# A change to a kernel

A Trainium2 kernel in raw Bass. Each change is traced through the code before it is run; then its result is given, and at the end why.

## The inputs

From the reference program:

~~~python
kernel_name = 'mk_cond_seq_d4_seqx_r8_6bc75e'
~~~

The reference program's inputs, by name, type and shape:

~~~text
x: float32 [16, 128, 128]
cond_1024: float32 [16, 128]
mask_BxSxSx11_ik0: int32 [16, 128, 128, 11]
mask_Bx1xSxS_ff0: float32 [16, 1, 128, 128]
L0_cond_ln_g: float32 [128]
L0_cond_ln_b: float32 [128]
L0_cond_Wg: float32 [128, 128]
L0_cond_bg: float32 [128]
L0_cond_Wb: float32 [128, 128]
L0_cond_bb: float32 [128]
L0_cond_Wqkv: float32 [384, 128]
L0_cond_bqkv: float32 [384]
L0_cond_Wp: float32 [128, 128]
L0_cond_bp: float32 [128]
L0_cond_W1: float32 [512, 128]
L0_cond_b1: float32 [512]
L0_cond_W2: float32 [128, 512]
L0_cond_b2: float32 [128]
L1_cond_W_self: float32 [128, 256]
L1_cond_b_self: float32 [128]
L1_cond_w_bias: float32 [11]
L1_cond_b_bias: float32 []
L1_cond_Wq: float32 [2, 128, 128]
L1_cond_bq: float32 [2, 128]
L1_cond_Wk: float32 [2, 128, 128]
L1_cond_bk: float32 [2, 128]
L1_cond_Wout: float32 [2, 16, 8, 128]
L1_cond_bout: float32 [2, 128]
L2_cond_ln_w: float32 [128]
L2_cond_ln_b: float32 [128]
L2_cond_cond_w: float32 [128, 256]
L2_cond_cond_b: float32 [256]
L2_cond_proj_in_w: float32 [128, 4096]
L2_cond_attn_proj_w: float32 [1024, 128]
L2_cond_attn_proj_b: float32 [128]
L2_cond_ff_proj_w: float32 [512, 128]
L2_cond_ff_proj_b: float32 [128]
L3_cond_w_proj: float32 [256, 128]
L3_cond_b_proj: float32 [256]
L3_cond_rms_weight: float32 [128]
~~~

## The kernel

This version passes the check below. Parts that the changes do not touch are left out, as marked.

~~~python
from contextlib import ExitStack
import concourse.bass as bass
from concourse import mybir
F32 = mybir.dt.float32
F32R = mybir.dt.float32r
BF16 = mybir.dt.bfloat16
I32 = mybir.dt.int32
ALU = mybir.AluOpType
ACT = mybir.ActivationFunctionType
AX = mybir.AxisListType.X
NB, S, D = 16, 128, 128
# ... lines 12 to 17 stand in the diff
NC0 = H0 // G
NG, NL = 20, 11
HC = 6
NC1 = 3
H1P = HC * NC1
GM = 4
# ... lines 24 to 27 left out
EPS = 1e-5
NEG = -9000000000000000.0
BIG_ROUND = 12582912.0
# ... lines 31 to 41 left out
BC_COLS, BC_N = columns(("bv0", D), ("bp0", D), ("b_self", D), ("bout", 2 * D), ("attn_b", D), ("ff_b", D),
                        ("w_bias", NL), ("b_bias", 1))
COL_COLS, COL_N = columns(("bq1", 2), ("bk1", 2), ("part_q", 1), ("part_k", 1))
CST_COLS, CST_N = columns(("ident", P), ("bd_k", H0 * NG), ("bd_v", NC1 * HC * HD0), ("cos", ROT), ("sin", ROT), ("sel4", NC0), ("sel8", H2 // 2))
def need(engine, sem, value):
    if isinstance(value, int) and value <= 0:
        return
    engine.wait_ge(sem, value)
def slots(engine, slot, first, last, total):
    for t in range(first):
        slot(t, t % 2)
    with engine.Fori(first // 2, last // 2) as i:
        for u in range(2):
            slot(2 * i + u, u)
    for t in range(last, total):
        slot(t, t % 2)
def one(b):
    return slice(b, b + 1) if isinstance(b, int) else bass.ds(b, 1)
def live(b):
    return not isinstance(b, int) or 0 <= b < NB
def build(nc, x, cond_t, cond_r, w0, bias_qk0, w1, wc, rows, bc, cols, cst_d, adj, w2, attn_w, ff_w, mask, mask_t, out,
          upto=3, dump=None):
    ctx = ExitStack()
    with ctx:
        def sb(name, shape, dt=F32, where=ctx):
            return where.enter_context(nc.sbuf_tensor(name, shape, dt))
        def sem(name):
            return ctx.enter_context(nc.semaphore(name))
        bank = [ctx.enter_context(nc.psum_tensor(f"bank{i}", [P, 512], F32)) for i in range(8)]
        X = sb("X", [P, NB, D])
        bc_sb = sb("bc_sb", [P, BC_N])
        cols_sb = sb("cols_sb", [P, COL_N])
        cst_sb = sb("cst_sb", [P, CST_N])
        carrier = sb("carrier", [P, 1])
        identB = sb("identB", [P, P], BF16)
        sel0 = sb("sel0", [P, NC0, P], BF16)
        eps_c = sb("eps_c", [P, 1])
        neg_half = sb("neg_half", [P, NB])
        AB0T = sb("AB0T", [P, 2, NB])
        AB2T = sb("AB2T", [P, 2, NB])
# ... lines 82 to 90 left out
        def cst(name):
            a, b = CST_COLS[name]
            return cst_sb[:, a:b]
        ident = cst("ident")
# ... lines 95 to 102 left out
        sel12 = sb("sel12", [3 * NC0, NC0, S], BF16, l0)
        mean0 = sb("mean0", [P, NB, 2], F32, l0)
        rstd0 = sb("rstd0", [P, NB], F32, l0)
# ... lines 106 to 140 left out
        cabs = sb("cabs", [NB, D], F32, raw)
        wabs = sb("wabs", [P, 2 * D], F32, raw)
        onesP = sb("onesP", [P, P], F32, raw)
        sb2 = sb("sb2", [NB, 2 * D], F32, raw)
        R2 = sb("R2", [NB, 2 * D], F32, raw)
        R3 = sb("R3", [NB, 2 * D], F32, raw)
        emb3 = sb("emb3", [NB, 2 * D], F32, raw)
        cq = sb("cq", [NB, D], F32, raw)
        cq_s = sb("cq_s", [NB, 3], F32, raw)
        wq = sb("wq", [P, 2 * D], F32, raw)
        wq_s = sb("wq_s", [P, 3], F32, raw)
        cqT = sb("cqT", [P, NB], F32, raw)
        condT = sb("condT", [P, NB], F32, raw)
        condR = sb("condR", [NB, D], F32, raw)
# ... lines 155 to 158 left out
        st_all = sb("st_all", [P, NB, 6], F32, raw)
        raw.close()
        Bc = sb("Bc", [P, NB, 2, NG], F32, l1)
        xs = sb("xs", [P, D], F32, l1)
# ... lines 163 to 173 left out
        VW = sb("VW", [HC * NG, 2, 2, H1P, HD0 + 1], F32, l1)
        aff = sb("aff", [P, 2, H0 * NG], F32, l1)
        mx1 = sb("mx1", [P, 2, H0], F32, l1)
        ex1 = sb("ex1", [P, 2, H1P * NG], F32, l1)
        exT = sb("exT", [HC * NG, 2, NC1 * S], F32, l1)
# ... lines 179 to 225 left out
        scr3 = nc.dram_tensor("scr3", (NB, 2 * D), F32, kind="Internal").ap()
# ... lines 227 to 230 left out
        def row(name):
            a, b = ROW_COLS[name]
            return rows_sb[:, a:b]
        def w0c(name):
            a, b = W0_COLS[name]
            return w0_sb[:, a:b]
        def wcc(name):
# ... lines 238 to 247 stand in the diff
        d_out = sem("d_out")
        s_qp, s_qpr, d_scr1, d_qp = sem("s_qp"), sem("s_qpr"), sem("d_scr1"), sem("d_qp")
        d_adj = sem("d_adj")
        d_w2, d_wo, d_mask, d_scr3, d_ab3 = sem("d_w2"), sem("d_wo"), sem("d_mask"), sem("d_scr3"), sem("d_ab3")
        s_act = sem("s_act")
        s_q = sem("s_q")
        s_p = sem("s_p")
        s_cqT, s_R2, s_R2T, s_R3 = sem("s_cqT"), sem("s_R2"), sem("s_R2T"), sem("s_R3")
# ... lines 256 to 273 left out
        a_at = sem("a_at")
# ... lines 275 to 278 left out
        a_h1 = sem("a_h1")
# ... lines 280 to 292 left out
        b_xs = sem("b_xs")
        b_rs = sem("b_rs")
        b_nz = sem("b_nz")
        b_cp = sem("b_cp")
        b_xT = sem("b_xT")
# ... lines 298 to 301 left out
        b_sTs = sem("b_sTs")
# ... lines 303 to 312 left out
        b_ex = sem("b_ex")
        b_eT = sem("b_eT")
        b_eTs = sem("b_eTs")
        b_PV = sem("b_PV")
# ... lines 317 to 367 left out
        def _(sp):
            sp.dma_start(condT[:, :], cond_t).then_inc(d_cond, 16)
# ... lines 370 to 383 stand in the diff
            sp.wait_ge(s_R0, 3)
            sp.dma_start(scr0, R0[:, :]).then_inc(d_scr0, 16)
            sp.wait_ge(d_scr0, 16)
            sp.dma_start(AB0[:, :, :], scr0.rearrange("(o b) d -> o b d", o=1).to_broadcast([P, NB, 2 * D]))\
                .then_inc(d_ab0, 16)
            sp.dma_start(w1_sb[:, :], w1).then_inc(d_w1, 16)
# ... lines 390 to 398 left out
            sp.dma_start(QP1[:, :, :], scr1.rearrange("(o b) d -> o b d", o=1).to_broadcast([P, NB, D]))\
                .then_inc(d_qp, 16)
            if upto == 0:
# ... lines 402 to 415 stand in the diff
                    .then_inc(d_ab3, 16)
                sp.dma_start(maskN[:, :, :], mask.rearrange("b q k -> q b k")).then_inc(d_mask, 16)
                sp.dma_start(maskT[:, :, :], mask_t.rearrange("b k q -> k b q")).then_inc(d_mask, 16)
                sp.wait_ge(c_out, 1)
                if upto == 2:
                    sp.wait_ge(c_out, NB)
                    sp.dma_start(out.rearrange("b t d -> t b d"), X[:, :, :]).then_inc(d_out, 16)
                    sp.wait_ge(d_out, 16)
                else:
                    with sp.Fori(0, NB) as b:
                        sp.wait_ge(c_out, b + 1)
                        sp.dma_start(out[bass.ds(b, 1), :, :].rearrange("b t d -> t b d"), X[:, bass.ds(b, 1), :])\
                            .then_inc(d_out, 16)
                    sp.wait_ge(d_out, 16 * NB)
            if upto == 1:
                sp.wait_ge(b_x2, NB)
                sp.dma_start(out.rearrange("b t d -> t b d"), X[:, :, :]).then_inc(d_out, 16)
                sp.wait_ge(d_out, 16)
        @block.tensor
        def _(pe):
            def busy(n, into):
                for _ in range(n):
                    pe.matmul(into[:, :], identB[:, :], sel0[:, :, :].rearrange("p c s -> p (c s)"), start=True,
                              stop=True)
            pe.wait_ge(d_cond, 64)
            pe.matmul(bank[7][0:NB, 0:2 * D], condT[:, :], wcc("gb"), start=True, stop=True).then_inc(s_gb0, 1)
            pe.matmul(bank[5][0:NB, 0:D], condT[:, :], wcc("self_q"), start=True, stop=True).then_inc(s_qp, 1)
# ... lines 443 to 457 stand in the diff
            def l0_slot(t, u):
                g, f, e = t, t - 1, t - 2
                front, att, end = live(g), live(f), live(e)
# ... lines 461 to 463 left out
                def scores(r):
# ... lines 465 to 470 left out
                    for c in range(NC0):
                        w = wide(c)
                        last = pe.matmul(bank[3 + r % 3][:, c * S:w * S], pack[rows_r, v, 0, c, :],
# ... lines 474 to 476 left out
                def scores_t(r):
# ... lines 478 to 482 left out
                    for c in range(NC0):
# ... lines 484 to 486 left out
                        last = pe.matmul(dst[:, c * S:(c + 1) * S], sel0[32 * r:32 * r + 8, c, :], mT0[32 * r:32 * r + 8, :],
                                         start=False, stop=True)
                    last.then_inc(a_ST, 1)
                def values(r):
# ... lines 491 to 494 left out
                    for c in range(NC0):
                        n = G * r + c
                        w = min(n + 4, H0)
                        last = pe.matmul(bank[6][:, n * VW0:w * VW0], P0[:, r % 2, c * S:(c + 1) * S],
# ... lines 499 to 504 left out
                def project(n, c):
                    last = pe.matmul(bank[1 + n][:, c * S:(c + 1) * S], w0c("qk"[n])[:, c * P:(c + 1) * P],
# ... lines 507 to 527 left out
                if end:
                    if isinstance(e, int) and e == 0:
                        pe.wait_ge(d_w1, 16)
# ... lines 531 to 536 left out
                    for c in range(NC0):
                        project(0, c)
# ... lines 539 to 544 stand in the diff
                    pe.matmul(bank[7][:, 128:256], nm0[:, :], identB[:, :], start=True, stop=True)\
                        .then_inc(a_mT, 1)
# ... lines 547 to 549 left out
                if att:
# ... lines 551 to 553 left out
                if att:
# ... lines 555 to 557 left out
                if att:
                    values(0)
                if front:
                    project(1, 3)
# ... lines 562 to 584 stand in the diff
            pe.wait_ge(g_bc, 4)
            for n in range(NB // GM):
                last = pe.transpose(bank[1][:, n * GM * NG:(n + 1) * GM * NG],
                                    vb1[:, GM * n:GM * (n + 1), :].rearrange("p a c -> p (a c)"),
                                    ident[0:GM * NG, 0:GM * NG])
# ... lines 590 to 595 stand in the diff
                def weighted(d):
                    need(pe, b_eTs, 2 * e + 1 + d)
                    if d == 0:
                        need(pe, b_VW, e + 1)
# ... lines 600 to 614 stand in the diff
                        need(pe, b_kbd, 2 * a + 1 + d)
# ... lines 616 to 621 stand in the diff
                    for d in range(2):
                        pe.matmul(bank[1][:, 256 + NG * d:256 + NG * (d + 1)], w1c("k")[:, d * D:(d + 1) * D],
                                  selfT[:, v, 0:NG], start=True, stop=True)
                    for d in range(2):
                        last = pe.matmul(bank[1][:, d * S:(d + 1) * S], w1c("q")[:, d * D:(d + 1) * D],
# ... lines 627 to 648 stand in the diff
                              w1c("out"), start=True, stop=True).then_inc(b_kv, 1)
            slots(pe, l1_slot, 4, NB, NB + 3)
# ... lines 651 to 655 left out
            def l2_slot(t, u):
                g, f, a = t, t - 1, t - 2
                lead, front, att = live(g), live(f), live(a)
                v = 1 - u
                def project(j):
# ... lines 661 to 672 left out
                    if j < 6:
# ... lines 674 to 677 left out
                        last = pe.matmul(dst[:, :], uTl[:, v, :], w2h[:, cs], start=False, stop=True)
                    else:
                        c0 = FF if j == 6 else 0
                        for c in range(FF // P):
                            last = pe.matmul(dst[:, c * S:(c + 1) * S], w_ff[:, c0 + c * P:c0 + (c + 1) * P],
                                             uT2[:, v, :], start=True, stop=True)
                    last.then_inc(c_pj, 1)
                def turn(j):
# ... lines 686 to 690 left out
                    for c in range(4):
                        last = pe.transpose(bank[3][:, c * S:(c + 1) * S], qkt[:, j % 2, c * P:(c + 1) * P], ident)
                    last.then_inc(c_T, 1)
                def rough(r):
# ... lines 695 to 699 left out
                    for c in range(4):
                        last = pe.matmul(bank[7][:, c * S:(c + 1) * S], qkB[h0:h0 + 64, 0, c0 + c, :],
                                         qkB[h0:h0 + 64, 1, c0 + c, :], start=True, stop=True)
                    last.then_inc(c_G, 1)
                def scores_t(r):
# ... lines 705 to 710 left out
                    for c in range(4):
# ... lines 712 to 714 left out
                        last = pe.matmul(dst, sel2[h0:h0 + 24, c0 + c, :], mT2[h0:h0 + 24, :],
                                         start=False, stop=True)
                    last.then_inc(c_ST, 1)
                def values(r):
# ... lines 719 to 723 left out
                    for c in range(4):
                        last = pe.matmul(bank[6][:, c * (HD2 + 1):(c + 1) * (HD2 + 1)],
# ... lines 726 to 792 left out
                if att:
# ... lines 794 to 797 left out
                    for c in range(FF // P):
                        last = pe.matmul(bank[0][:, 384:512], ffT[:, u, c, :], w_fo[:, c, :], start=False,
# ... lines 800 to 807 left out
            slots(pe, l2_slot, 4, NB, NB + 2)
        @block.vector
        def _(dve):
            dve.wait_ge(s_gb0, 1)
            dve.wait_ge(d_cond, 64)
            dve.tensor_tensor(gb0[:, :], bank[7][0:NB, 0:2 * D], row("gb0"), ALU.add).then_inc(s_R0, 1)
            dve.wait_ge(s_R0, 1)
            dve.tensor_tensor(R0[:, D:2 * D], gb0[:, 0:D], row("ln_b0"), ALU.mult).then_inc(s_R0, 1)
            dve.tensor_tensor(R0[:, 0:D], gb0[:, 0:D], row("ln_g0"), ALU.mult)
            dve.wait_ge(s_R0, 2)
# ... lines 818 to 830 stand in the diff
                dve.tensor_copy(bqk_part[:, n, :], rest).then_inc(s_bq, 1)
                if n < 2:
                    dve.wait_ge(s_bq, 2 * n + 1)
# ... lines 834 to 839 stand in the diff
                instruction.then_inc(s_q, 1)
# ... lines 841 to 852 stand in the diff
                def maxima(r):
# ... lines 854 to 856 left out
                    dve.tensor_reduce(m0[:, r, :], bank[3 + r % 3][:, :].rearrange("p (c k) -> p c k", c=NC0),
                                      AX, ALU.max).then_inc(a_max, 1)
                def packed(n):
                    need(dve, a_rnd, 2 * g + 1 + n)
                    need(dve, a_ST, NC0 * (g - 1))
                    dve.tensor_tensor(pack[:, u, n, :, :].rearrange("p c s -> p (c s)"), bank[1 + n][:, :],
                                      rnd[:, n, :], ALU.subtract).then_inc(a_pack, 1)
# ... lines 864 to 901 left out
                if live(e):
                    need(dve, a_h1, e + 1)
                    dve.bn_stats(st0[:, :], h1[:, u, :]).then_inc(a_bn, 1)
                if live(e):
# ... lines 906 to 908 left out
                    dve.bn_aggr(mv0[:, u, :], st0[:, :]).then_inc(a_bn, 1)
                if live(e):
                    for n, (flt, lab, cnt, vb) in enumerate(((labF0, lab0, cnt0, vb0), (labF1, lab1, cnt1, vb1))):
                        need(dve, g_flt, 2 * e + 1 + n)
                        dve.tensor_reduce(cnt[:, e, :], flt[:, :].rearrange("p (m l) -> p m l", l=NL),
                                          AX, ALU.add).then_inc(g_cnt, 1)
                        need(dve, g_lab, 2 * e + 1 + n)
# ... lines 916 to 924 stand in the diff
                    dve.reciprocal(rc0[:, :], O[:, :, HD0]).then_inc(a_rc, 1)
                    need(dve, a_rc, f + 1)
                    need(dve, a_atT, f)
                    dve.scalar_tensor_tensor(out=at0[:, :].rearrange("p (h d) -> p h d", h=H0), in0=O[:, :, 0:HD0],
# ... lines 929 to 974 stand in the diff
            dve.wait_ge(g_cnt, 2 * NB)
            dve.wait_ge(g_vb, 2 * NB)
            for cnt, vb in ((cnt0, vb0), (cnt1, vb1)):
                dve.tensor_scalar(cnt[:, :, :], cnt[:, :, :], 0.0, NEG, ALU.is_le, ALU.mult).then_inc(g_bc, 1)
# ... lines 979 to 988 left out
            dve.wait_ge(g_bc, 6)
# ... lines 990 to 995 stand in the diff
                def affinity(d):
                    need(dve, b_S, 2 * a + 1 + d)
                    need(dve, b_ex, 2 * a - 1 + d)
                    dve.scalar_tensor_tensor(
                        out=aff[:, d, :].rearrange("p (h m) -> p h m", m=NG),
                        in0=bank[3 + d][:, 0:H0 * NG].rearrange("p (h m) -> p h m", m=NG), scalar=1.0 / HD0 ** 0.5,
                        in1=Bc[:, a, d, :].unsqueeze(1).to_broadcast([P, H0, NG]), op0=ALU.mult, op1=ALU.add)\
                        .then_inc(b_aff, 1)
                def maximum(d):
                    need(dve, b_aff, 2 * a + 1 + d)
# ... lines 1006 to 1014 stand in the diff
                    need(dve, b_xs, g + 1)
                    dve.tensor_reduce(rsum[:, :], xs[:, :], AX, ALU.add).then_inc(b_rs, 1)
                if live(a):
                    maximum(0)
                if live(g):
                    need(dve, b_rs, g + 1)
# ... lines 1021 to 1023 left out
                if live(g):
                    need(dve, b_nz, g + 1)
                    need(dve, b_self, g)
                    dve.scalar_tensor_tensor(out=cpart[:, :], in0=QP1[:, g, :], scalar=nz[:, :], in1=bcv("b_self"),
                                             op0=ALU.mult, op1=ALU.add).then_inc(b_cp, 1)
                if live(a):
                    maximum(1)
                if live(g):
                    need(dve, b_sf, g + 1)
                    need(dve, b_cp, g + 1)
                    need(dve, b_sB, g)
# ... lines 1035 to 1040 stand in the diff
                if live(e):
                    need(dve, b_rc, e + 1)
                    dve.tensor_tensor(on1[:, :, :].rearrange("p e (h d) -> p e h d", h=H0), O[:, :, :, 0:HD0],
                                      rc1[:, :, :].unsqueeze(3).to_broadcast([P, 2, H0, HD0]), ALU.mult)\
# ... lines 1045 to 1050 left out
                if live(f):
                    need(dve, b_kv, f + 1)
                    need(dve, b_PV, 2 * (f - 1))
                    dve.tensor_tensor(VW[:, v, :, :, 0:HD0],
                                      bank[2][0:HC * NG, 0:288].rearrange("p (e h d) -> p e h d", e=2, d=HD0),
                                      cst("bd_v")[0:HC * NG, :].rearrange("p (h d) -> p h d", d=HD0).unsqueeze(1)
                                      .to_broadcast([HC * NG, 2, H1P, HD0]), ALU.mult).then_inc(b_VW, 1)
                if live(e):
# ... lines 1059 to 1065 stand in the diff
            dve.wait_ge(e_l, NB)
            dve.memset(nm2[:, :], 0.0).then_inc(c_const, 1)
            dve.tensor_tensor(bsum2[:, :], bcv("attn_b"), bcv("ff_b"), ALU.add).then_inc(c_const, 1)
            inv_s = 1.41421 / 2.0 ** 0.5
            def l2_slot(t, u):
                g, f, a, e = t, t - 1, t - 2, t - 3
                lead, front, att, tail = live(g), live(f), live(a), live(e)
                v = 1 - u
                def masked(r):
                    need(dve, c_ST, 4 * a + r + 1)
                    need(dve, c_PV, 4 * a + r - 1)
                    dve.tensor_tensor(P2[:, r % 2, :].rearrange("p (h q) -> p h q", h=G),
                                      bank[4 + r % 2][:, :].rearrange("p (h q) -> p h q", h=G),
                                      maskT[:, one(a), :].to_broadcast([P, G, S]), ALU.add).then_inc(c_SM, 1)
# ... lines 1080 to 1089 left out
                def rotate(j):
# ... lines 1091 to 1096 left out
                    for n in range(2):
                        x0, x1 = (1 - n) * ROT // 2, n * ROT // 2
                        last = dve.tensor_tensor(rsin[:, :, x1:x1 + ROT // 2], src[:, :, x0:x0 + ROT // 2],
# ... lines 1100 to 1198 left out
                if front:
# ... lines 1200 to 1216 left out
                    dve.tensor_tensor(mr2[:, 1, :, :], mr2[:, 0, :, :], parts[:, :, 8:16], ALU.subtract)\
# ... lines 1218 to 1220 left out
                if tail:
                    need(dve, c_y, e + 1)
                    dve.tensor_tensor(X[:, e, :], y3[:, :], AB3[:, e, D:2 * D], ALU.add).then_inc(c_out, 1)
            slots(dve, l2_slot, 4, NB, NB + 3)
        @block.scalar
        def _(act):
            act.wait_ge(d_cond, 64)
# ... lines 1228 to 1239 stand in the diff
                    need(act, a_ST, NC0 * f + r + 1)
                    need(act, a_PV, NC0 * f + r - 1)
                    act.activation(P0[:, r % 2, :], bank[3 + (r + 1) % 3][:, :], ACT.Exp).then_inc(a_P, 1)
                def rounded(n):
# ... lines 1244 to 1246 left out
                    act.activation(rnd[:, n, :], bank[1 + n][:, :], ACT.Copy, scale=cols_sb[:, c0:c0 + 1])\
# ... lines 1248 to 1278 left out
            slots(act, l0_slot, 4, NB - 2, NB + 2)
            if upto < 1:
                return
            def l1_slot(t, u):
                g, f, a, e = t, t - 1, t - 2, t - 3
                v = 1 - u
                def exps(d):
                    need(act, b_sub, 2 * a + 1 + d)
                    need(act, b_eT, 2 * a - 1 + d)
                    act.activation(ex1[:, d, 0:H0 * NG], aff[:, d, :], ACT.Exp).then_inc(b_ex, 1)
                if live(g):
# ... lines 1290 to 1295 stand in the diff
                    need(act, b_kbd, 2 * f)
                    for d in range(2):
                        c0 = COL_COLS["bk1"][0] + d
                        act.activation(kT1[:, d, :], bank[1][:, 256 + NG * d:256 + NG * (d + 1)], ACT.Identity,
                                       bias=cols_sb[:, c0:c0 + 1]).then_inc(b_kT, 1)
                    for d in range(2):
# ... lines 1302 to 1312 stand in the diff
                if live(g):
                    cs = bass.ds(g * W2P, W2P)
                    act.activation(w2h[:, cs], w2raw[:, cs], ACT.Copy).then_inc(e_h, 1)
                    need(act, b_sT, g + 1)
                    need(act, b_q, g - 1)
                    act.activation(selfT[:, u, :], bank[0][:, 256:384], ACT.Copy).then_inc(b_sTs, 1)
                    act.activation(selfR[:, u, :, :],
                                   bank[0][:, 256:256 + NG].unsqueeze(1).to_broadcast([P, HC, NG]), ACT.Copy)\
                        .then_inc(b_sTs, 1)
            act.wait_ge(d_w2, 16)
            slots(act, l1_slot, 4, NB, NB + 3)
# ... lines 1324 to 1327 left out
            def l2_slot(t, u):
                g, f, a, e = t, t - 1, t - 2, t - 3
                lead, front, att, tail = live(g), live(f), live(a), live(e)
# ... lines 1331 to 1397 left out
                if att:
                    results(1)
                    need(act, c_tab, a)
                    act.activation(tab[:, :], eps_c[:, :], ACT.Exp).then_inc(c_tab, 1)
                if front:
                    need(act, c_mT, f + 1)
                    need(act, c_ST, 4 * f)
                    act.activation(mT2[:, :], bank[7][:, 0:128], ACT.Copy).then_inc(c_mTs, 1)
            slots(act, l2_slot, 4, NB, NB + 3)
        @block.gpsimd
        def _(pool):
            pool.memset(onesP[:, :], 1.0).then_inc(s_one, 1)
            pool.memset(eps_c[:, :], EPS).then_inc(s_const, 1)
            pool.memset(neg_half[:, :], -0.5).then_inc(s_const, 1)
            pool.memset(nm0[:, :], 0.0).then_inc(s_const, 1)
            for n in range(2):
# ... lines 1414 to 1429 stand in the diff
                if live(e):
                    need(pool, a_h1, e)
                    pool.tensor_tensor(xb0[:, :], X[:, e, :], bcv("bp0"), ALU.add).then_inc(a_xb, 1)
                if live(e):
                    for n, (flt, lab, parts, m) in enumerate(((labF0, lab0, P, NG), (labF1, lab1, GM * NG, GN))):
                        need(pool, g_flt, 2 * e + 1 + n)
                        need(pool, g_vb, 2 * e - 1 + n)
                        pool.tensor_tensor(lab[:, :].rearrange("p (m l) -> p m l", l=NL),
                                           flt[:, :].rearrange("p (m l) -> p m l", l=NL),
                                           w_lab[0:parts, :].unsqueeze(1).to_broadcast([parts, m, NL]),
                                           ALU.mult).then_inc(g_lab, 1)
                if live(e):
                    need(pool, a_bn, 2 * e + 2)
                    pool.tensor_tensor(ve0[:, :], mv0[:, u, 1:2], eps_c[:, :], ALU.add).then_inc(a_ve, 1)
# ... lines 1444 to 1458 left out
            def l1_slot(t, u):
# ... lines 1460 to 1491 left out
            def l2_slot(t, u):
                g, f, a, e = t, t - 1, t - 2, t - 3
                lead, front, att, tail = live(g), live(f), live(a), live(e)
# ... lines 1495 to 1530 left out
    (wq, bq), (wk, bk), (wv, bv) = (per_head(t) for t in range(3))
# ... lines 1532 to 1546 left out
    bc = np.concatenate([placed(bv).reshape(-1)] + [g[k].reshape(-1) for k in (
        "L0_cond_bp", "L1_cond_b_self", "L1_cond_bout", "L2_cond_attn_proj_b", "L2_cond_ff_proj_b",
        "L1_cond_w_bias", "L1_cond_b_bias")])[None]
    part = np.arange(P) % 32 // HD0
    part_q, part_k = np.array([0, 1, 0, 1], np.float32)[part], np.array([0, 0, 1, 1], np.float32)[part]
    cols = np.stack([*g["L1_cond_bq"], *g["L1_cond_bk"], part_q, part_k], axis=1)
# ... lines 1553 to 1557 left out
    cst = np.concatenate([np.eye(P, dtype=np.float32), bd_k, np.tile(bd_v, (1, NC1)), cos, cos, -sin, sin,
                          (np.arange(P)[:, None] % NC0 == np.arange(NC0)[None]).astype(np.float32),
                          (np.arange(P)[:, None] % 8 == np.arange(8)[None]).astype(np.float32)], axis=1)
# ... lines 1561 to 1582 left out
~~~

## The check

Each version is built for the chip and then run in the instruction-level simulator with its race detector on. The run must end, and the outputs must be finite and agree with the reference within bounds. A version can fail by a data race, a semaphore race, a deadlock, NaN or inf, wrong values, a read of memory that it has not written, or a refusal by the build. The simulator fills memory that was never written with NaN and refuses most reads of bytes that still belong to an earlier tile. The race detector takes semaphore waits and drains, with what follows from them, as order. Queue order serves between TensorE's matmuls and transposes, except in the row-tile case below; on another engine it does not order a compute instruction's write after an earlier compute instruction's read, whatever the distance. It also counts as data races, when nothing orders them, two engines on one PSUM bank and 32-partition quadrant, reads included; two matmuls from different row tiles of one tiling mode into one bank and quadrant; and two Pool instructions in which different Q7 cores both read or both write the same 16 partitions, the cores being counted from each operand's start partition. A wait on an engine's compute instruction covers its earlier compute instructions. Most reads of SBUF or PSUM bytes last written under another tensor's name are refused, padding included.

## Change 1, to the kernel above

~~~diff
--- before.py
+++ after.py
@@ -12,6 +12,9 @@
 P = 128
 H0, HD0 = 16, 8
 WARM = 12
+START = 12
+DRAIN = 8
+FILL = 4
 BUSY = 4
 VW0 = 32
 G = 4
@@ -238,10 +241,10 @@
             a, b = WC_COLS[name]
             return wc_sb[:, a:b]
         d_x = [sem(f"d_x{n}") for n in range(4)]
-        d_cond, d_w0, d_bc, d_w1 = sem("d_cond"), sem("d_w0"), sem("d_bc"), sem("d_w1")
+        d_cond, d_cst, d_w0, d_bc, d_w1 = sem("d_cond"), sem("d_cst"), sem("d_w0"), sem("d_bc"), sem("d_w1")
         d_scr0, d_ab0, d_bqk = sem("d_scr0"), sem("d_ab0"), sem("d_bqk")
         s_const = sem("s_const")
-        s_idr = sem("s_idr")
+        s_sel = sem("s_sel")
         s_gb0, s_R0, s_R0T, s_AB0T = sem("s_gb0"), sem("s_R0"), sem("s_R0T"), sem("s_AB0T")
         s_st, s_mean0, s_ve, s_rstd0 = sem("s_st"), sem("s_mean0"), sem("s_ve"), sem("s_rstd0")
         s_bq = sem("s_bq")
@@ -370,14 +373,15 @@
             sp.dma_start(condR[:, :], cond_r).then_inc(d_cond, 16)
             sp.dma_start(wc_sb[:, :], wc).then_inc(d_cond, 16)
             sp.dma_start(rows_sb[:, :], rows.to_broadcast([NB, ROW_N])).then_inc(d_cond, 16)
-            sp.dma_start(cst_sb[:, :], cst_d).then_inc(d_bc, 16)
+            sp.dma_start(cst_sb[:, :], cst_d).then_inc(d_cst, 16)
             sp.dma_start(w0_sb[:, :], w0).then_inc(d_w0, 16)
             sp.dma_start(bqk_raw[:, :], bias_qk0).then_inc(d_w0, 16)
             x_tok = x.rearrange("b t d -> t b d")
             for n in range(4):
                 sp.dma_start(X[:, 4 * n:4 * n + 4, :], x_tok[:, 4 * n:4 * n + 4, :]).then_inc(d_x[n], 16)
-            sp.dma_start(bc_sb[:, :], bc.to_broadcast([P, BC_N])).then_inc(d_bc, 16)
-            sp.dma_start(cols_sb[:, :], cols).then_inc(d_bc, 16)
+                if n == 0:
+                    sp.dma_start(bc_sb[:, :], bc.to_broadcast([P, BC_N])).then_inc(d_bc, 16)
+                    sp.dma_start(cols_sb[:, :], cols).then_inc(d_bc, 16)
             sp.wait_ge(s_bq, 5)
             for n in range(3):
                 sp.dma_start(bqk[NC0 * n:NC0 * (n + 1), :], bqk_part[:, n, :]).then_inc(d_bqk, 16)
@@ -402,14 +406,14 @@
                 sp.wait_ge(a_x1, NB)
                 sp.dma_start(out.rearrange("b t d -> t b d"), X[:, :, :]).then_inc(d_out, 16)
                 sp.wait_ge(d_out, 16)
-            sp.wait_ge(s_R3, 2)
-            sp.dma_start(scr3, R3[:, :]).then_inc(d_scr3, 16)
-            sp.wait_ge(d_scr3, 16)
             n2 = 3 * H2 * HD2
             sp.dma_start(w2raw[:, :], w2[:, 0:n2]).then_inc(d_w2, 16)
             sp.dma_start(w_ff[:, :], w2[:, n2:n2 + 2 * FF]).then_inc(d_wo, 16)
             sp.dma_start(w_at[:, :, :], attn_w.rearrange("(c p) n -> p c n", p=P)).then_inc(d_wo, 16)
             sp.dma_start(w_fo[:, :, :], ff_w.rearrange("(c p) n -> p c n", p=P)).then_inc(d_wo, 16)
+            sp.wait_ge(s_R3, 2)
+            sp.dma_start(scr3, R3[:, :]).then_inc(d_scr3, 16)
+            sp.wait_ge(d_scr3, 16)
             if upto >= 2:
                 sp.wait_ge(b_x2, NB)
                 sp.dma_start(AB3[:, :, :], scr3.rearrange("(o b) d -> o b d", o=1).to_broadcast([P, NB, 2 * D]))\
@@ -443,15 +447,15 @@
             pe.wait_ge(s_act, 1)
             pe.matmul(bank[4][0:NB, 0:2 * D], siluT[:, :], wcc("sb"), start=True, stop=True).then_inc(s_p, 1)
             pe.wait_ge(s_R0, 3)
-            pe.wait_ge(d_bc, 48)
+            pe.wait_ge(d_cst, 16)
             for n in range(2):
                 last = pe.transpose(bank[6][:, n * NB:(n + 1) * NB], R0[:, n * D:(n + 1) * D], ident[0:NB, 0:NB])
             last.then_inc(s_R0T, 1)
+            pe.wait_ge(s_sel, 3)
+            busy(START, bank[2])
             pe.wait_ge(s_one, 1)
             pe.wait_ge(s_q, 1)
             pe.matmul(bank[3][:, 0:1], onesP[:, :], wq_s[:, 0:1], start=True, stop=True).then_inc(s_p, 1)
-            pe.wait_ge(s_const, 7)
-            pe.wait_ge(s_idr, 1)
             pe.wait_ge(d_w0, 32)
             pe.wait_ge(d_bqk, 48)
             pe.wait_ge(s_AB0T, 1)
@@ -539,6 +543,8 @@
                 if front:
                     need(pe, a_pack, 2 * g)
                     busy(BUSY, bank[2])
+                elif att:
+                    busy(DRAIN, bank[2])
                 if att:
                     need(pe, a_nm, 2 * f + 2)
                     need(pe, a_V, min(g + 1, NB) if isinstance(g, int) else g + 1)
@@ -562,23 +568,29 @@
                 if att:
                     scores_t(2)
                     values(1)
+                    if isinstance(g, int) and g == 2:
+                        pe.wait_ge(a_h1, 1)
+                        pe.wait_ge(s_q, 16)
+                        pe.wait_ge(s_R2, 3)
+                        pe.transpose(bank[0][:, 0:NB], cq[:, :], ident[0:NB, 0:NB]).then_inc(s_p, 1)
+                        for n in range(2):
+                            last = pe.transpose(bank[0][:, (n + 1) * NB:(n + 2) * NB], R2[:, n * D:(n + 1) * D],
+                                                ident[0:NB, 0:NB])
+                        last.then_inc(s_R2T, 1)
+                    if isinstance(g, int) and g == 3:
+                        pe.wait_ge(a_h1, 2)
+                        pe.matmul(bank[0][0:NB, 0:2 * D], cqT[:, :], wq[:, :], start=True, stop=True).then_inc(s_p, 1)
                     scores_t(3)
                     values(2)
                     values(3)
                 if isinstance(g, int) and g == 0:
-                    second_setup()
-            def second_setup():
-                pe.wait_ge(s_q, 16)
-                pe.transpose(bank[5][:, 0:NB], cq[:, :], ident[0:NB, 0:NB]).then_inc(s_p, 1)
-                pe.wait_ge(s_R2, 3)
-                for n in range(2):
-                    last = pe.transpose(bank[4][:, n * NB:(n + 1) * NB], R2[:, n * D:(n + 1) * D], ident[0:NB, 0:NB])
-                last.then_inc(s_R2T, 1)
-                pe.wait_ge(s_cqT, 1)
-                pe.matmul(bank[3][0:NB, 0:2 * D], cqT[:, :], wq[:, :], start=True, stop=True).then_inc(s_p, 1)
-                busy(WARM, bank[6])
-                pe.wait_ge(s_cqT, 2)
-                pe.wait_ge(s_R3, 2)
+                    pe.wait_ge(s_q, 2)
+                    pe.wait_ge(s_R2, 1)
+                    busy(WARM, bank[6])
+                if isinstance(g, int) and g == 2:
+                    pe.wait_ge(s_cqT, 2)
+                if isinstance(g, int) and g == 3:
+                    pe.wait_ge(s_R3, 1)
             slots(pe, l0_slot, 4, NB - 2, NB + 2)
             if upto < 1:
                 return
@@ -590,6 +602,7 @@
             last.then_inc(g_bcT, 1)
             pe.wait_ge(g_bc, 5)
             pe.wait_ge(a_h1, NB)
+            pe.wait_ge(a_at, NB)
             def l1_slot(t, u):
                 g, f, a, e = t, t - 1, t - 2, t - 3
                 v = 1 - u
@@ -600,15 +613,12 @@
                         need(pe, b_on, e)
                     w = HC * (HD0 + 1)
                     for c in range(NC1):
-                        last = pe.matmul(bank[7][:, (NC1 * d + c) * w:(NC1 * d + c + 1) * w],
+                        n = min(c + 2, NC1)
+                        last = pe.matmul(bank[7][:, (NC1 * d + c) * w:(NC1 * d + n) * w],
                                          exT[:, d, c * S:(c + 1) * S],
-                                         VW[:, v, d, c * HC:(c + 1) * HC, :].rearrange("p h d -> p (h d)"),
+                                         VW[:, v, d, c * HC:n * HC, :].rearrange("p h d -> p (h d)"),
                                          start=True, stop=True)
                     last.then_inc(b_PV, 1)
-                if live(g):
-                    need(pe, b_xs, g + 1)
-                    need(pe, b_sTs, 2 * g)
-                    pe.transpose(bank[0][:, 0:S], xs[:, :], ident).then_inc(b_xT, 1)
                 if live(a):
                     for d in range(2):
                         need(pe, b_qs, 2 * a + 2)
@@ -616,6 +626,18 @@
                         need(pe, b_aff, 2 * a - 1 + d)
                         pe.matmul(bank[3 + d][:, 0:H0 * NG], qT1[:, u, d, :], kbd[:, u, d, :], start=True,
                                   stop=True).then_inc(b_S, 1)
+                if live(g):
+                    need(pe, b_xs, g + 1)
+                    need(pe, b_sTs, 2 * g)
+                    pe.transpose(bank[0][:, 0:S], xs[:, :], ident).then_inc(b_xT, 1)
+                if live(e):
+                    for d in range(2):
+                        need(pe, b_ex, 2 * e + 1 + d)
+                        need(pe, b_eTs, 2 * e - 1 + d)
+                        for c in range(NC1):
+                            last = pe.transpose(bank[5 + d][0:HC * NG, c * S:(c + 1) * S],
+                                                ex1[:, d, c * HC * NG:(c + 1) * HC * NG], ident)
+                        last.then_inc(b_eT, 1)
                 if live(f):
                     need(pe, b_sTs, 2 * f + 2)
                     need(pe, b_qs, 2 * f)
@@ -627,22 +649,16 @@
                                          selfT[:, v, :], start=True, stop=True)
                     last.then_inc(b_q, 1)
                 if live(g):
+                    if not live(e):
+                        busy(FILL, bank[6])
                     need(pe, b_xTs, g + 1)
                     pe.matmul(bank[0][:, 128:256], xT1[:, :], w1c("self"), start=True, stop=True).then_inc(b_sf, 1)
                 if live(e):
-                    for d in range(2):
-                        need(pe, b_ex, 2 * e + 1 + d)
-                        need(pe, b_eTs, 2 * e - 1 + d)
-                        for c in range(NC1):
-                            last = pe.transpose(bank[5 + d][0:HC * NG, c * S:(c + 1) * S],
-                                                ex1[:, d, c * HC * NG:(c + 1) * HC * NG], ident)
-                        last.then_inc(b_eT, 1)
+                    weighted(0)
+                    weighted(1)
                 if live(g):
                     need(pe, b_self, g + 1)
                     pe.transpose(bank[0][:, 256:384], selfTok[:, :], ident).then_inc(b_sT, 1)
-                if live(e):
-                    weighted(0)
-                    weighted(1)
                 if live(f):
                     need(pe, b_VW, f)
                     pe.matmul(bank[2][0:HC * NG, 0:288], selfR[:, v, :, :].rearrange("p r m -> p (r m)"),
@@ -818,13 +834,6 @@
             dve.tensor_tensor(R0[:, D:2 * D], R0[:, D:2 * D], gb0[:, D:2 * D], ALU.add).then_inc(s_R0, 1)
             dve.wait_ge(s_qp, 1)
             dve.tensor_copy(qp_r[:, :], bank[5][0:NB, 0:D]).then_inc(s_qpr, 1)
-            for b in range(NB):
-                if b % 4 == 0:
-                    dve.wait_ge(d_x[b // 4], 16)
-                dve.bn_stats(st_all[:, b, :], X[:, b, :]).then_inc(s_st, 1)
-            for b in range(NB):
-                dve.wait_ge(s_st, b + 1)
-                dve.bn_aggr(mean0[:, b, :], st_all[:, b, :]).then_inc(s_mean0, 1)
             dve.wait_ge(d_w0, 32)
             rest = bqk_raw[:, :]
             for n in range(3):
@@ -834,6 +843,10 @@
                     dve.tensor_tensor(bqk_rest[:, n, :], rest, bqk_part[:, n, :], ALU.subtract).then_inc(s_bq, 1)
                     dve.wait_ge(s_bq, 2 * n + 2)
                     rest = bqk_rest[:, n, :]
+            dve.wait_ge(d_x[0], 16)
+            dve.bn_stats(st_all[:, 0, :], X[:, 0, :]).then_inc(s_st, 1)
+            dve.wait_ge(s_st, 1)
+            dve.bn_aggr(mean0[:, 0, :], st_all[:, 0, :]).then_inc(s_mean0, 1)
             steps = iter(range(1, 100))
             def step(instruction):
                 k = next(steps)
@@ -841,12 +854,50 @@
                 dve.wait_ge(s_q, k)
             dve.wait_ge(s_act, 3)
             step(dve.tensor_reduce(wq_s[:, 0:1], wabs[:, :], AX, ALU.add))
-            dve.wait_ge(s_mean0, NB)
-            dve.wait_ge(s_rstd0, 1)
+            dve.wait_ge(s_p, 1)
+            dve.tensor_tensor(sb2[:, :], bank[4][0:NB, 0:2 * D], row("cond_b"), ALU.add).then_inc(s_R2, 1)
             def input_of(n):
                 need(dve, a_xnT, n)
                 dve.tensor_scalar(xn[:, :], X[:, n, :], mean0[:, n, 0:1], rstd0[:, one(n)],
                                   ALU.subtract, ALU.mult).then_inc(a_xn, 1)
+            dve.wait_ge(s_rstd0, 1)
+            input_of(0)
+            for b in range(1, NB):
+                if b % 4 == 0:
+                    dve.wait_ge(d_x[b // 4], 16)
+                dve.bn_stats(st_all[:, b, :], X[:, b, :]).then_inc(s_st, 1)
+            for b in range(1, NB):
+                dve.wait_ge(s_st, b + 1)
+                dve.bn_aggr(mean0[:, b, :], st_all[:, b, :]).then_inc(s_mean0, 1)
+            dve.wait_ge(s_p, 2)
+            step(dve.tensor_scalar(wq_s[:, 1:2], bank[3][:, 0:1], 1.0 / (2 * D * D), EPS, ALU.mult, ALU.max))
+            dve.wait_ge(s_const, 5)
+            dve.wait_ge(d_bc, 32)
+            def second_setup():
+                dve.wait_ge(s_R2, 1)
+                dve.scalar_tensor_tensor(out=R2[:, D:2 * D], in0=sb2[:, 0:D], scalar=1.0, in1=row("ln_b2"),
+                                         op0=ALU.add, op1=ALU.mult).then_inc(s_R2, 1)
+                dve.scalar_tensor_tensor(out=R2[:, 0:D], in0=sb2[:, 0:D], scalar=1.0, in1=row("ln_w2"),
+                                         op0=ALU.add, op1=ALU.mult)
+                dve.wait_ge(s_R2, 2)
+                dve.tensor_tensor(R2[:, D:2 * D], R2[:, D:2 * D], sb2[:, D:2 * D], ALU.add).then_inc(s_R2, 1)
+                step(dve.tensor_reduce(cq_s[:, 0:1], cabs[:, :], AX, ALU.max))
+                step(dve.tensor_scalar(cq_s[:, 0:1], cq_s[:, 0:1], EPS, None, ALU.max))
+                step(dve.tensor_scalar(cq_s[:, 2:3], cq_s[:, 0:1], 1.0 / 127.0, None, ALU.mult))
+                step(dve.reciprocal(cq_s[:, 1:2], cq_s[:, 2:3]))
+                step(dve.tensor_scalar(cq[:, :], condR[:, :], cq_s[:, 1:2], None, ALU.mult))
+                step(dve.tensor_scalar(cq[:, :], cq[:, :], BIG_ROUND, None, ALU.add))
+                step(dve.tensor_scalar(cq[:, :], cq[:, :], BIG_ROUND, 127.0, ALU.subtract, ALU.min))
+                step(dve.tensor_scalar(cq[:, :], cq[:, :], -128.0, cq_s[:, 2:3], ALU.max, ALU.mult))
+                step(dve.tensor_tensor(cq[:, :], cq[:, :], condR[:, :], ALU.subtract))
+                step(dve.reciprocal(wq_s[:, 2:3], wq_s[:, 1:2]))
+                step(dve.tensor_scalar(wq[:, :], wcc("proj"), wq_s[:, 2:3], None, ALU.mult))
+                step(dve.tensor_scalar(wq[:, :], wq[:, :], BIG_ROUND, None, ALU.add))
+                step(dve.tensor_scalar(wq[:, :], wq[:, :], BIG_ROUND, 1.0, ALU.subtract, ALU.min))
+                step(dve.tensor_tensor(cq[:, :], cq[:, :], condR[:, :], ALU.add))
+                step(dve.tensor_scalar(wq[:, :], wq[:, :], -1.0, wq_s[:, 1:2], ALU.max, ALU.mult))
+                step(dve.tensor_tensor(wq[:, :], wq[:, :], wcc("proj"), ALU.subtract))
+                step(dve.tensor_tensor(wq[:, :], wq[:, :], wcc("proj"), ALU.add))
             def l0_slot(t, u):
                 g, f, e, z = t, t - 1, t - 2, t - 3
                 v = 1 - u
@@ -916,9 +967,26 @@
                         dve.tensor_reduce(vb[:, e, :], lab[:, :].rearrange("p (m l) -> p m l", l=NL),
                                           AX, ALU.add).then_inc(g_vb, 1)
                 if live(g + 1):
+                    if isinstance(g, int) and g == 0:
+                        dve.wait_ge(s_rstd0, 2)
                     input_of(g + 1)
                 if live(g):
                     packed(1)
+                if isinstance(t, int) and t == 1:
+                    second_setup()
+                if isinstance(t, int) and t == 2:
+                    dve.wait_ge(s_p, 3)
+                    dve.wait_ge(s_R2T, 1)
+                    dve.tensor_copy(cqT[:, :], bank[0][:, 0:NB]).then_inc(s_cqT, 1)
+                    dve.tensor_copy(AB2T[:, :, :], bank[0][:, NB:3 * NB].rearrange("p (n b) -> p n b", n=2))\
+                        .then_inc(s_cqT, 1)
+                if isinstance(t, int) and t == 3:
+                    dve.wait_ge(s_p, 4)
+                    dve.tensor_tensor(emb3[:, :], bank[0][0:NB, 0:2 * D], row("b_proj"), ALU.add).then_inc(s_R3, 1)
+                    dve.wait_ge(s_R3, 1)
+                    dve.tensor_copy(R3[:, D:2 * D], emb3[:, D:2 * D])
+                    dve.scalar_tensor_tensor(out=R3[:, 0:D], in0=emb3[:, 0:D], scalar=1.0, in1=row("rms_w"),
+                                             op0=ALU.add, op1=ALU.mult).then_inc(s_R3, 1)
                 if live(f):
                     need(dve, a_PV, NC0 * f + NC0)
                     O = bank[6][:, 0:H0 * VW0].rearrange("p (h d) -> p h d", h=H0)
@@ -929,46 +997,6 @@
                                              scalar=1.0 / D ** 0.5,
                                              in1=rc0[:, :].unsqueeze(2).to_broadcast([P, H0, HD0]),
                                              op0=ALU.mult, op1=ALU.mult).then_inc(a_at, 1)
-            input_of(0)
-            dve.wait_ge(s_p, 1)
-            dve.tensor_tensor(sb2[:, :], bank[4][0:NB, 0:2 * D], row("cond_b"), ALU.add).then_inc(s_R2, 1)
-            dve.wait_ge(s_R2, 1)
-            dve.scalar_tensor_tensor(out=R2[:, D:2 * D], in0=sb2[:, 0:D], scalar=1.0, in1=row("ln_b2"),
-                                     op0=ALU.add, op1=ALU.mult).then_inc(s_R2, 1)
-            dve.scalar_tensor_tensor(out=R2[:, 0:D], in0=sb2[:, 0:D], scalar=1.0, in1=row("ln_w2"),
-                                     op0=ALU.add, op1=ALU.mult)
-            dve.wait_ge(s_R2, 2)
-            dve.tensor_tensor(R2[:, D:2 * D], R2[:, D:2 * D], sb2[:, D:2 * D], ALU.add).then_inc(s_R2, 1)
-            step(dve.tensor_reduce(cq_s[:, 0:1], cabs[:, :], AX, ALU.max))
-            step(dve.tensor_scalar(cq_s[:, 0:1], cq_s[:, 0:1], EPS, None, ALU.max))
-            step(dve.tensor_scalar(cq_s[:, 2:3], cq_s[:, 0:1], 1.0 / 127.0, None, ALU.mult))
-            step(dve.reciprocal(cq_s[:, 1:2], cq_s[:, 2:3]))
-            step(dve.tensor_scalar(cq[:, :], condR[:, :], cq_s[:, 1:2], None, ALU.mult))
-            step(dve.tensor_scalar(cq[:, :], cq[:, :], BIG_ROUND, None, ALU.add))
-            step(dve.tensor_scalar(cq[:, :], cq[:, :], BIG_ROUND, 127.0, ALU.subtract, ALU.min))
-            step(dve.tensor_scalar(cq[:, :], cq[:, :], -128.0, cq_s[:, 2:3], ALU.max, ALU.mult))
-            step(dve.tensor_tensor(cq[:, :], cq[:, :], condR[:, :], ALU.subtract))
-            dve.wait_ge(s_p, 2)
-            step(dve.tensor_scalar(wq_s[:, 1:2], bank[3][:, 0:1], 1.0 / (2 * D * D), EPS, ALU.mult, ALU.max))
-            step(dve.reciprocal(wq_s[:, 2:3], wq_s[:, 1:2]))
-            step(dve.tensor_scalar(wq[:, :], wcc("proj"), wq_s[:, 2:3], None, ALU.mult))
-            step(dve.tensor_scalar(wq[:, :], wq[:, :], BIG_ROUND, None, ALU.add))
-            step(dve.tensor_scalar(wq[:, :], wq[:, :], BIG_ROUND, 1.0, ALU.subtract, ALU.min))
-            step(dve.tensor_tensor(cq[:, :], cq[:, :], condR[:, :], ALU.add))
-            step(dve.tensor_scalar(wq[:, :], wq[:, :], -1.0, wq_s[:, 1:2], ALU.max, ALU.mult))
-            step(dve.tensor_tensor(wq[:, :], wq[:, :], wcc("proj"), ALU.subtract))
-            step(dve.tensor_tensor(wq[:, :], wq[:, :], wcc("proj"), ALU.add))
-            dve.wait_ge(s_p, 3)
-            dve.tensor_copy(cqT[:, :], bank[5][:, 0:NB]).then_inc(s_cqT, 1)
-            dve.wait_ge(s_R2T, 1)
-            dve.tensor_copy(AB2T[:, :, :], bank[4][:, 0:2 * NB].rearrange("p (n b) -> p n b", n=2)).then_inc(s_cqT, 1)
-            dve.wait_ge(s_p, 4)
-            dve.tensor_tensor(emb3[:, :], bank[3][0:NB, 0:2 * D], row("b_proj"), ALU.add).then_inc(s_R3, 1)
-            dve.wait_ge(s_R3, 1)
-            dve.tensor_copy(R3[:, D:2 * D], emb3[:, D:2 * D])
-            dve.scalar_tensor_tensor(out=R3[:, 0:D], in0=emb3[:, 0:D], scalar=1.0, in1=row("rms_w"), op0=ALU.add,
-                                     op1=ALU.mult).then_inc(s_R3, 1)
-            dve.wait_ge(s_const, 7)
             slots(dve, l0_slot, 4, NB - 2, NB + 3)
             if upto < 1:
                 return
@@ -990,6 +1018,11 @@
             dve.wait_ge(a_x1, NB)
             dve.wait_ge(d_qp, 16)
             dve.wait_ge(g_pad, 3)
+            dve.wait_ge(d_scr3, 16)
+            def staged(n):
+                need(dve, b_xT, n)
+                need(dve, b_rs, n)
+                dve.tensor_copy(xs[:, :], X[:, n, :]).then_inc(b_xs, 1)
             def l1_slot(t, u):
                 g, f, a, e = t, t - 1, t - 2, t - 3
                 v = 1 - u
@@ -1006,9 +1039,6 @@
                     dve.tensor_reduce(mx1[:, d, :], aff[:, d, :].rearrange("p (h m) -> p h m", m=NG), AX,
                                       ALU.max).then_inc(b_mx, 1)
                 O = bank[7][:, 0:2 * H1P * (HD0 + 1)].rearrange("p (e h d) -> p e h d", e=2, d=HD0 + 1)[:, :, 0:H0, :]
-                if live(g):
-                    need(dve, b_xT, g)
-                    dve.tensor_copy(xs[:, :], X[:, g, :]).then_inc(b_xs, 1)
                 if live(a):
                     affinity(0)
                 if live(g):
@@ -1035,6 +1065,8 @@
                     need(dve, b_sT, g)
                     dve.tensor_tensor(selfTok[:, :], cpart[:, :], bank[0][:, 128:256], ALU.add)\
                         .then_inc(b_self, 1)
+                if live(g + 1):
+                    staged(g + 1)
                 if live(e):
                     need(dve, b_PV, 2 * e + 2)
                     dve.reciprocal(rc1[:, :, :], O[:, :, :, HD0]).then_inc(b_rc, 1)
@@ -1059,7 +1091,8 @@
                     need(dve, b_sum, 2 * e + 2)
                     dve.scalar_tensor_tensor(out=X[:, e, :], in0=sum1[:, 1, :], scalar=0.0, in1=X[:, e, :],
                                              op0=ALU.max, op1=ALU.add).then_inc(b_x2, 1)
-            slots(dve, l1_slot, 4, NB, NB + 3)
+            staged(0)
+            slots(dve, l1_slot, 4, NB - 2, NB + 3)
             if upto < 2:
                 return
             dve.wait_ge(b_x2, NB)
@@ -1228,12 +1261,17 @@
             act.activation(siluT[:, :], condT[:, :], ACT.Silu).then_inc(s_act, 1)
             act.activation(cabs[:, :], condR[:, :], ACT.Abs).then_inc(s_act, 1)
             act.activation(wabs[:, :], wcc("proj"), ACT.Abs).then_inc(s_act, 1)
-            act.wait_ge(d_bc, 48)
-            act.activation(identB[:, :], ident, ACT.Copy).then_inc(s_idr, 1)
+            act.wait_ge(d_cst, 16)
+            act.activation(identB[:, :], ident, ACT.Copy).then_inc(s_sel, 1)
+            act.activation(sel0[:, :, :], cst("sel4").unsqueeze(2).to_broadcast([P, NC0, P]), ACT.Copy)\
+                .then_inc(s_sel, 1)
+            act.activation(sel12[:, :, :], cst("sel4")[0:3 * NC0, :].unsqueeze(2).to_broadcast([3 * NC0, NC0, S]),
+                           ACT.Copy).then_inc(s_sel, 1)
             act.wait_ge(s_R0T, 1)
             act.activation(AB0T[:, :, :], bank[6][:, 0:2 * NB].rearrange("p (n b) -> p n b", n=2), ACT.Copy)\
                 .then_inc(s_AB0T, 1)
             act.wait_ge(s_AB0T, 1)
+            act.wait_ge(d_bc, 32)
             def l0_slot(t, u):
                 g, f, e = t, t - 1, t - 2
                 def exps(r):
@@ -1290,6 +1328,11 @@
                     need(act, b_xT, g + 1)
                     need(act, b_sf, g)
                     act.activation(xT1[:, :], bank[0][:, 0:S], ACT.Copy).then_inc(b_xTs, 1)
+                if live(e):
+                    for d in range(2):
+                        need(act, b_eT, 2 * e + 1 + d)
+                        need(act, b_PV, 2 * e - 1 + d)
+                        act.activation(exT[:, d, :], bank[5 + d][0:HC * NG, 0:NC1 * S], ACT.Copy).then_inc(b_eTs, 1)
                 if live(f):
                     need(act, b_q, f + 1)
                     need(act, b_S, 2 * (f - 1))
@@ -1302,11 +1345,6 @@
                         c0 = COL_COLS["bq1"][0] + d
                         act.activation(qT1[:, v, d, :], bank[1][:, d * S:(d + 1) * S], ACT.Identity,
                                        bias=cols_sb[:, c0:c0 + 1]).then_inc(b_qs, 1)
-                if live(e):
-                    for d in range(2):
-                        need(act, b_eT, 2 * e + 1 + d)
-                        need(act, b_PV, 2 * e - 1 + d)
-                        act.activation(exT[:, d, :], bank[5 + d][0:HC * NG, 0:NC1 * S], ACT.Copy).then_inc(b_eTs, 1)
                 if live(a):
                     exps(0)
                     exps(1)
@@ -1414,16 +1452,16 @@
                 pool.memset(V0[:, n, :, HD0], 1.0)
                 pool.memset(V0[:, n, :, HD0 + 1:VW0], 0.0).then_inc(s_const, 1)
             pool.wait_ge(s_const, 5)
-            pool.wait_ge(s_mean0, NB)
-            pool.tensor_tensor(rstd0[:, :], mean0[:, :, 1], eps_c[:, :].to_broadcast([P, NB]), ALU.add)\
-                .then_inc(s_ve, 1)
-            pool.wait_ge(s_ve, 1)
-            pool.tensor_tensor(rstd0[:, :], rstd0[:, :], neg_half[:, :], ALU.pow).then_inc(s_rstd0, 1)
-            pool.wait_ge(d_bc, 48)
-            pool.tensor_copy(sel12[:, :, :], cst("sel4")[0:3 * NC0, :].unsqueeze(2).to_broadcast([3 * NC0, NC0, S]))\
-                .then_inc(s_const, 1)
-            pool.tensor_copy(sel0[:, :, :], cst("sel4").unsqueeze(2).to_broadcast([P, NC0, P]))\
-                .then_inc(s_const, 1)
+            def deviations(first, end):
+                pool.wait_ge(s_mean0, end)
+                pool.tensor_tensor(rstd0[:, first:end], mean0[:, first:end, 1],
+                                   eps_c[:, :].to_broadcast([P, end - first]), ALU.add).then_inc(s_ve, 1)
+                pool.wait_ge(s_ve, 1 if first == 0 else 2)
+                pool.tensor_tensor(rstd0[:, first:end], rstd0[:, first:end], neg_half[:, first:end], ALU.pow)\
+                    .then_inc(s_rstd0, 1)
+            deviations(0, 1)
+            deviations(1, NB)
+            pool.wait_ge(d_bc, 32)
             w_lab = bcv("w_bias")
             def l0_slot(t, u):
                 f, e = t - 1, t - 2
~~~

### Trace

1. Hunks in order.
   - Constants START, DRAIN and FILL are added.
   - `d_cst` splits off `d_bc`, and `s_sel` replaces `s_idr`.
   - SP moves the bc/cols loads up and the layer-2 weight loads ahead of `s_R3`.
   - PE gets new start waits, filler matmuls in banks 2 and 6, and a second setup moved to slots 2 and 3 in bank 0.
   - PE layer 1 is reordered, `weighted` gets wider writes, and a wait on `a_at` appears.
   - DVE splits its statistics and spreads setup over slots 1 to 3. It waits on `d_scr3`, and `staged` writes `xs` a slot early.
   - ACT takes over `sel0` and `sel12`, and moves the `exT` copies up. Pool splits `rstd0`.

2. Constants load. cst now raises `d_cst` to 16, and bc plus cols raise `d_bc` to 32. PE waits `d_cst, 16` before its transposes; ACT waits it before `identB`. DVE has no direct wait, yet reads `cst("bd_v")` later. It waits `s_p, 2`, and that matmul follows PE's `d_cst` wait, so the order carries over. DVE, ACT and Pool each wait `d_bc, 32`, the full sum of two DMAs. As the Trainium skill's DMA page says, only the full count proves landing.

3. `s_const` falls from 7 to 5: eps_c, neg_half, nm0 and two V0 memsets make 5. PE drops its wait on it, though it reads V0's ones. DVE waits `s_const, 5` before its slots, and PE reaches V0 only after DVE's `a_pack`. sel0, sel12 and identB are three ACT writes, matched by `s_sel, 3`, before the first `busy`.

4. Statistics. Pool's `deviations(0, 1)` waits `s_mean0, 1`, which only DVE's first bn_aggr meets. DVE waits `s_rstd0, 1`, then reads column 0. Pool's second call writes columns 1 to 15, disjoint from that read. Slot 0 waits `s_rstd0, 2` before `input_of(1)`. The `s_ve` waits are 1 and 2, in order. Each X quarter is awaited at b = 4, 8, 12, the first earlier.

5. Can the start hang? DVE needs `s_p, 1` (PE after `s_act, 1`), then `s_p, 2` (PE after `s_R0, 3`, `s_sel, 3`, `s_q, 1`). All precede it: `s_q` 1 is the wq_s reduce, issued before. `d_bqk` needs `s_bq` 5, also earlier. No loop.

6. Old PSUM readers. Bank 3 is read by the second step (`s_q` 2) and bank 4 by sb2 (`s_R2` 1). Bank 5 is read by qp_r, earlier on DVE than sb2. PE waits `s_q, 2` and `s_R2, 1` at the end of slot 0, so all three are free before slot 1. Bank 6's AB0T reader is covered by `s_AB0T, 1` before the slots, so `busy(WARM, bank[6])` is ordered.

7. Step numbers: two before the slots, then cq_s takes 3 to 6, cq 7 to 11, reciprocal 12, wq 13 to 15, cq add 16, wq 17 to 19. PE's `s_q, 16` is the final cq. The matmul on wq in slot 3 follows PE's `s_cqT, 2`, which DVE raises after waiting for step 19. `s_R2, 3` covers both R2 halves.

8. Slot 2, bank 0. PE waits `a_h1, 1`, raised for e = 0, whose end work stands earlier in the slot. It transposes and raises `s_p` to 3 and `s_R2T` to 1. DVE waits both before either copy, so no write overlaps a read. PE waits `s_cqT, 2` at slot end. Slot 3: `a_h1, 2`, `s_p` 4, emb3 read, and `s_R3, 1` at slot end. Could DVE block PE? DVE reaches the wait after `packed(1)`, whose projection PE issued before the transposes. The s_q and R2 values come from slot 1. The other bank 0 uses of layer 0 are in omitted lines.

9. `busy(DRAIN, bank[2])` runs at t = 16 with no `a_pack` wait of its own. Is DVE still reading bank 2 for g = 15? `scores` reads pack of f under `v`. The maxima of f feed nm of f, and the mask transpose follows this point, so scores precede it. Their wait is omitted, but pack of 15 is needed there. It closes by that dependence as far as printed.

10. SP weights. w2raw, w_ff, w_at and w_fo are now loaded before R3 is done. Their allocation is omitted, so sharing with the raw region cannot be tested. DVE's new `d_scr3, 16` orders the R3 read before xs. ACT's first layer-1 write waits `b_xT, 1`, which follows xs.

11. Wide `weighted`: w = 54. c = 0 writes columns 0:108, c = 1 writes 54:162, c = 2 writes 108:162. Each start overwrites, and PE writes land in issue order per the PSUM page, so every block ends with its own product. d = 1 starts at 162 and ends at 324. VW slices reach head 18 = H1P, in bounds.

12. PE layer-1 order at t = 3: S(1), transpose of xs 3, eT(0), q/k(2), self, weighted(0), selfTok, kv. eT(0) needs `b_ex` 1 and 2, from ACT in slot 2. ACT does xT1, exT, then the f copies, then exps. exT needs `b_eT` from this slot, and `b_PV` 2e-1+d from the last. exps(a) needs `b_eT` 2a-1+d, already issued. weighted needs `b_VW` e+1, from slot e+1. No cycle.

13. `busy(FILL, bank[6])` runs for t = 0 to 2 only. Bank 6's last layer-0 reader is the at0 operation, and `pe.wait_ge(a_at, NB)` covers it and the reciprocal. ACT's first bank 6 read comes after eT in slot 3.

14. `staged(n)` waits `b_xT, n` and `b_rs, n`: the transpose and the reduce of xs n-1. In slot g it runs after selfTok, whose `b_sf` follows that transpose. DVE loop trips end at t = 13, staging 14; static t = 14 stages 15; t = 15 stages nothing. Parity stays right. Bank 0 regions still chain by `b_sTs`, `b_xTs` and `b_self`.

15. Weighing: no printed line gives a fault. The riskiest access is the setup in bank 0 during slots 2 and 3, closed by `pe.wait_ge(a_h1, 1)` and the slot-end `s_cqT, 2` in slot 2, and by `a_h1, 2` and the slot-end `s_R3, 1` in slot 3. Residual doubt lies in the omitted allocation of w2raw and omitted bank 0 users. The forecast is a pass.

Verdict before the run: it passes the check (chance of passing: 80 in 100).

### Result

The version passed the check.

## Why change 1 passed

A near version failed with a data race:

~~~text
PsumBankConflict: PSUM bank conflict (core 0): PE WRITE(bank6) and the earlier Activation READ(bank6) both use PSUM bank 6, partitions 0-31, and nothing orders them: the earlier instruction is Activation instruction #7 and engine PE is only synchronized with Activation instructions through #6.
Prior Instruction I-4700 : ACT Activation wait:S[s_R0T]>=1 out=[dt.float32@AB0T_set:[[32, 128], [1, 32]]] in=[dt.float32@bank6_set:[[512, 128], [1, 32]], 0, 1, 0] func=ActivationFunctionType.Copy  update:S[s_AB0T]++1
[cut]
~~~

From that version to this one:

~~~diff
--- before.py
+++ after.py
@@ -13,7 +13,8 @@
 H0, HD0 = 16, 8
 WARM = 12
-START = 16
+START = 12
+DRAIN = 8
 FILL = 4
-BUSY = 3
+BUSY = 4
 VW0 = 32
 G = 4
@@ -451,9 +452,9 @@
                 last = pe.transpose(bank[6][:, n * NB:(n + 1) * NB], R0[:, n * D:(n + 1) * D], ident[0:NB, 0:NB])
             last.then_inc(s_R0T, 1)
+            pe.wait_ge(s_sel, 3)
+            busy(START, bank[2])
             pe.wait_ge(s_one, 1)
             pe.wait_ge(s_q, 1)
             pe.matmul(bank[3][:, 0:1], onesP[:, :], wq_s[:, 0:1], start=True, stop=True).then_inc(s_p, 1)
-            pe.wait_ge(s_sel, 3)
-            busy(START, bank[6])
             pe.wait_ge(d_w0, 32)
             pe.wait_ge(d_bqk, 48)
@@ -543,4 +544,6 @@
                     need(pe, a_pack, 2 * g)
                     busy(BUSY, bank[2])
+                elif att:
+                    busy(DRAIN, bank[2])
                 if att:
                     need(pe, a_nm, 2 * f + 2)
~~~

The place where it could most easily have broken is the first filler burst. PE transposes R0 into bank 6, and ACT later reads `bank[6][:, 0:2 * NB]` into AB0T. ACT's printed order is siluT, cabs, wabs, identB, sel0, sel12, AB0T. The three `s_sel` increments sit on #4 to #6, and the AB0T copy is #7.

The near version had `pe.wait_ge(s_sel, 3)` and then `busy(START, bank[6])`, ahead of `pe.wait_ge(s_AB0T, 1)`. Its message names that pair: PE's bank 6 write against ACT #7, with PE "only synchronized with Activation instructions through #6". Waiting on the operands of the filler did not free its destination.

Here the burst is `busy(START, bank[2])`. No printed setup instruction before it uses bank 2. The next filler in bank 6, `busy(WARM, bank[6])`, stands at the end of slot 0, after `pe.wait_ge(s_AB0T, 1)`.

The deciding rule is that two engines on one PSUM bank and 32-partition quadrant need an order. The PSUM page of the Trainium skill and the message both give it, so the near version's missing order is a hazard on the chip too. No chip run is shown.

The trace in hindsight. The forecast was right. Step 6 decided the bank 6 side: AB0T's reader "is covered by `s_AB0T, 1` before the slots", which holds for `busy(WARM, bank[6])`. The gap is the START burst: step 3 checked its operands only, and its destination, bank 2, was never tested against earlier users. Step 15 ranked bank 0 as riskiest instead. Steps 8, 9 and 10 rested partly on left-out lines: other bank 0 users, the wait in `scores`, and the allocation of w2raw. The pass settles those three doubts for the simulator only.

To carry over. When filler matmuls are added or moved, check the destination bank as well as the operands: every other engine's earlier read of that bank and quadrant needs a wait before the burst, and a wait for an earlier instruction of that engine does not cover a later read.
